# A change to a kernel

A Trainium2 kernel in raw Bass. Each change is traced through the code before it is run; then its result is given, and at the end why.

## The inputs

From the reference program:

~~~python
kernel_name = 'mk_seq_postln_d1_jaxref_r8_41af75'
~~~

The reference program's inputs, by name, type and shape:

~~~text
L0_attn_hidden_states: float32 [8, 512, 128]
L0_attn_W_in: float32 [512, 128]
L0_attn_conv_w: float32 [256, 4]
L0_attn_conv_b: float32 [256]
L0_attn_log_dt: float32 [256]
L0_attn_log_A_real: float32 [256, 8]
L0_attn_A_imag: float32 [256, 8]
L0_attn_C_re: float32 [256, 8]
L0_attn_C_im: float32 [256, 8]
L0_attn_D: float32 [256]
L0_attn_W_out: float32 [128, 256]
L0_ffn_gate_w: float32 [8, 128]
L0_ffn_gate_b: float32 [8]
L0_ffn_expert_bias: float32 [8]
L0_ffn_w1: float32 [8, 128, 512]
L0_ffn_b1: float32 [8, 512]
L0_ffn_w2: float32 [8, 512, 128]
L0_ffn_b2: float32 [8, 128]
~~~

## The kernel

This version passes the check below. Parts that the changes do not touch are left out, as marked.

~~~python
import math
from contextlib import ExitStack
import numpy as np
import concourse.bass as bass
from concourse import mybir
F32 = mybir.dt.float32
I32 = mybir.dt.int32
U32 = mybir.dt.uint32
ALU = mybir.AluOpType
ACT = mybir.ActivationFunctionType
AX = mybir.AxisListType
P = 128
BATCH, SEQ, DM = 8, 512, 128
CHAN, STATES, TAPS = 256, 8, 4
EXPERTS, DFF = 8, 512
TOKENS = BATCH * SEQ
CHUNK = P
CHUNKS = SEQ // CHUNK
TILES = TOKENS // P
PAIRS = TILES // 2
GH = 8
GROUPS = CHAN // GH
LAGS = CHUNKS - 1
SCOLS = LAGS * BATCH
KLEN = CHUNK + 1
KROW = 2 * CHUNK
BLOCKS = TILES + EXPERTS - 1
REGION = TOKENS + P
QUADS = TILES // 4
# ... lines 30 to 32 left out
FCH = DFF // P
# ... lines 34 to 40 left out
X_BANKS, Z_BANKS = (0, 1, 4, 5), (2, 3, 6, 7)
A_BATCH = 4
XPAD = TAPS - 1
EARLY = 14
ROWS_RING, OUT_RING, STAGE_RING, DEEP = 12, 8, 4, 4
X1_RING = 8
def wait_past(engine, semaphore, count):
    if not isinstance(count, int) or count > 0:
        engine.wait_ge(semaphore, count)
def wait_apart(engine, semaphore, count):
# ... lines 51 to 57 stand in the diff
    toeplitz = bass.AP(kext.tensor, 0, [[1, P], [KROW, CHAN], [1, CHUNK]])
# ... lines 59 to 72 stand in the diff
        CR = sb("CR", [P, GROUPS * KLEN])
        TR = sb("TR", [P, T_SLOTS * GH * CHUNK])
        RE = sb("RE", [P, 4096 + 3840])
        RW, EN = RE[:, 0:4096], RE[:, 4096:]
        Btab = BR[:, :].rearrange("p (m r n g) -> p m r n g", m=3, r=2, g=GROUPS)
        Ctab = CR[:, :].rearrange("p (g j) -> p g j", g=GROUPS)
# ... lines 79 to 82 left out
        decay_row = RW[:, 0:2048]
        turns_row = RW[:, 2048:4096]
        decay = RE[:, 0:3 * 2048].rearrange("p (m c) -> p m c", m=LAGS)
        XT = sb("XT", [P, A_BATCH, XPAD + SEQ])
        Win = sb("Win", [P, 2 * CHAN])
# ... lines 88 to 94 stand in the diff
        sm = EN[:, 2048:2816].rearrange("p (i g) -> p i g", i=24)
        smt = EN[:, 3584:3584 + 2 * GROUPS].rearrange("p (i g) -> p i g", i=2)
        quarter = sb("quarter", [P, 1])
        tau = sb("tau", [P, LAGS])
        jrow = EN[:, 2976:2976 + KLEN]
        phase = sb("phase", [P, 1])
        epscol = sb("epscol", [P, 1])
        mask16 = sb("mask16", [P, 2 * GH])
        mask8 = sb("mask8", [P, GH])
        Kx = TR[:, 4096:4096 + 2 * KROW].rearrange("p (j c) -> p j c", j=2)
        dskip = sb("dskip", [P, 2])
        ident = sb("ident", [P, P])
# ... lines 107 to 131 stand in the diff
        pos = late(216, 4 * X1_RING, U32).rearrange("p (s k) -> p s k", s=X1_RING)
        posf = late(44, 4)
        tail = late(48, EXPERTS, I32)
        ebase = late(56, EXPERTS)
        free_row = late(64, EXPERTS)
        total = late(72, EXPERTS)
        brow = late(352, BLOCKS + 1)
        bexpf = late(136, BLOCKS + 1)
        bexp = late(176, BLOCKS + 1, I32)
        cnt = late(80, 4 * EXPERTS).rearrange("p (i e) -> p i e", e=EXPERTS)
# ... lines 142 to 149 stand in the diff
        B2 = CR[:, 0:1024].rearrange("p (e d) -> p e d", e=EXPERTS)
        rows_home = X[:, :, :].rearrange("p c t -> p (c t)")
        XS = rows_home[:, 0:ROWS_RING * ROW].rearrange("p (s c) -> p s c", s=ROWS_RING)
        F = rows_home[:, 2048:2048 + OUT_RING * DM].rearrange("p (s c) -> p s c", s=OUT_RING)
        stage_home = Z[:, :, :].rearrange("p t c -> p (t c)")
# ... lines 155 to 164 stand in the diff
        s_win = sem("w_in_loaded")
        s_cw = sem("conv_loaded")
        s_late = sem("late_weights_loaded")
# ... lines 168 to 173 stand in the diff
        s_wx = sem("conv_weights_ready")
        s_const = sem("constants_ready")
        s_pstep = sem("pool_step")
# ... lines 177 to 197 left out
        s_xb = sem("x_biased")
# ... lines 199 to 212 left out
        s_v = sem("states_ready")
        s_y = sem("group_done")
        s_yc = sem("mixer_output_copied")
# ... lines 216 to 235 stand in the diff
        s_pl = sem("places_step")
        s_oh = sem("one_hot_ready")
        s_cp = sem("counts_ready")
        s_pos = sem("positions_ready")
        s_be2 = sem("block_experts_ready")
        s_sc = [sem(f"rows_dispatched{k}") for k in range(X1_RING)]
        s_rconst = sem("routing_constants_ready")
# ... lines 243 to 248 left out
        s_b1 = sem("first_biases_loaded")
# ... lines 250 to 262 left out
        def block_of(step, behind):
            n = step - behind
            return n if 0 <= n < BLOCKS else None
# ... lines 266 to 276 stand in the diff
        block = ctx.enter_context(nc.Block(no_gpsimd_drain=True))
        @block.sync
        def _(sp):
            sp.dma_start(prm[:, :, :], states).then_inc(s_params, 16)
            sp.dma_start(cw_row[:, :], conv_w.rearrange("t c -> (t c)").unsqueeze(0)).then_inc(s_cw, 16)
            for b in range(2, A_BATCH):
                load_batch(sp, b)
            sp.dma_start(cbias[:, :], conv_b.to_broadcast([P, CHAN])).then_inc(s_cb, 16)
            sp.dma_start(dskip[:, :], d_skip).then_inc(s_late, 16)
            sp.dma_start(gwT[:, :], gate_w_t).then_inc(s_late, 16)
            sp.dma_start(gbias[:, 0, :], gate_b.to_broadcast([P, EXPERTS])).then_inc(s_late, 16)
            sp.dma_start(gbias[:, 1, :], expert_bias.to_broadcast([P, EXPERTS])).then_inc(s_late, 16)
            sp.wait_ge(s_dec, 2)
            sp.dma_start(rows_dram[0, :].rearrange("(n g) -> n g", g=GROUPS), sm[0:64, AR, :]).then_inc(s_rows, 16)
            sp.dma_start(rows_dram[1, :].rearrange("(n g) -> n g", g=GROUPS), sm[0:64, TURNS, :]).then_inc(s_rows, 16)
            sp.wait_ge(s_rows, 32)
            sp.dma_start(decay_row, rows_dram[0:1, :].to_broadcast([P, 2048])).then_inc(s_rowl, 16)
            sp.dma_start(turns_row, rows_dram[1:2, :].to_broadcast([P, 2048])).then_inc(s_rowl, 16)
            for b in range(A_BATCH, BATCH):
                sp.wait_ge(s_a, (b - A_BATCH) * 2 + 2)
                load_batch(sp, b)
            sp.wait_ge(s_kx, 3)
            sp.dma_start(kext.rearrange("(j p) c -> p j c", p=P), Kx[:, :, :]).then_inc(s_kd, 16)
            sp.wait_ge(s_kd, 16)
            def load_toeplitz(r, k):
                group = r * T_SLOTS + k
                if not isinstance(r, int):
                    sp.wait_ge(s_tm, group - (T_SLOTS - 1))
# ... lines 305 to 337 stand in the diff
                sp.dma_start(slots_dram[bass.ds(row, P), :], empty_row).then_inc(s_tails, 16)
            w1_rows = w1.rearrange("e d f -> (e d) f")
            last_row = EXPERTS * REGION + (spare - 1) * P
            def load_slots(n, row):
                slot, turn = n % ROWS_RING, n // ROWS_RING
# ... lines 343 to 345 left out
                sp.dma_start(XS[:, slot, :], slots_dram[bass.ds(row, P), :]).then_inc(s_xs[slot], 16)
            def stage_weights(n, e):
                wait_past(sp, s_up, n - (STAGE_RING - 1))
                sp.dma_start(WS[:, n % STAGE_RING, :], w1_rows[bass.ds(e * P, P), :]).then_inc(s_ws[n % STAGE_RING], 16)
# ... lines 350 to 354 left out
            for k in range(X1_RING):
                sp.wait_ge(s_sc[k], QUADS // X1_RING * 64)
# ... lines 357 to 371 left out
        def _(pool):
            nc.gpsimd.memset(XT[:, :, 0:XPAD], 0.0).then_inc(s_pad, 1)
            nc.gpsimd.iota(jrow[:, :], [[1, KLEN]], base=0, channel_multiplier=0, allow_small_or_imprecise_dtypes=True)
            nc.gpsimd.iota(tau[:, :], [[CHUNK, LAGS]], base=CHUNK - 1, channel_multiplier=-1,
                           allow_small_or_imprecise_dtypes=True)\
# ... lines 377 to 379 left out
            nc.gpsimd.affine_select(out=mask16[:, :], in_=mask16[:, :], compare_op=ALU.is_ge, fill=0.0, base=0,
                                    pattern=[[-GH, 2 * GH]], channel_multiplier=1).then_inc(s_pstep, 1)
            pool.wait_ge(s_pstep, 2)
            nc.gpsimd.affine_select(out=mask16[:, :], in_=mask16[:, :], compare_op=ALU.is_ge, fill=0.0, base=GH - 1,
                                    pattern=[[GH, 2 * GH]], channel_multiplier=-1).then_inc(s_pstep, 1)
            pool.wait_ge(s_pstep, 3)
            nc.gpsimd.tensor_tensor(mask8[:, :], mask16[:, 0:GH], mask16[:, GH:2 * GH], ALU.add).then_inc(s_const, 1)
            nc.gpsimd.memset(Sel, 0.0).then_inc(s_sel0, 1)
            nc.gpsimd.memset(Kx[:, :, :], 0.0).then_inc(s_const, 1)
# ... lines 389 to 392 left out
            nc.gpsimd.affine_select(out=ident[:, :], in_=ident[:, :], compare_op=ALU.is_equal, fill=0.0, base=0,
                                    pattern=[[-1, P]], channel_multiplier=1).then_inc(s_const, 1)
            def group_tables(r, k):
# ... lines 396 to 399 left out
                nc.gpsimd.tensor_tensor(
                    BC[:, k, 0:LAGS, :].rearrange("p m (r n) -> p m r n", r=2),
                    Btab[:, :, :, :, one].rearrange("p m r n g -> p m r (n g)"),
                    falls.unsqueeze(2).to_broadcast([P, LAGS, 2, GH * STATES]), ALU.mult).then_inc(s_bc, 1)
# ... lines 404 to 406 left out
            pool.wait_ge(s_a, PAIRS)
            for k in range(2):
                group_tables(0, k)
            with pool.Fori(1, GROUPS // 2) as r:
# ... lines 411 to 426 stand in the diff
            nc.gpsimd.memset(empty_row[:, TOKEN_COL:TOKEN_COL + 1].bitcast(U32), NO_TOKEN).then_inc(s_rconst, 1)
            nc.gpsimd.memset(x1_tokens[:, :, TOKEN_COL + 1:], 0.0)
# ... lines 429 to 435 stand in the diff
            nc.gpsimd.memset(before, 1.0).then_inc(s_rconst, 1)
# ... lines 437 to 443 stand in the diff
                wait_apart(pool, s_f7, n + 1)
                pool.indirect_dma_start(
                    out_rows, bass.IndirectOffsetOnAxis(XS[:, n % ROWS_RING, TOKEN_COL:TOKEN_COL + 1].bitcast(U32), 0),
                    F[:, slot, :], None, bounds_check=TOKENS - 1, oob_is_err=False).then_inc(s_out[slot], 16)
        @block.scalar
        def _(act):
            act.dma_start(Win[:, :], w_in_t).then_inc(s_win, 16)
# ... lines 451 to 456 left out
            nc.scalar.activation(sm[:, TH, :], sm[:, AR, :], ACT.Tanh, scale=0.5).then_inc(s_tanh, 1)
            act.wait_ge(s_ang, 1)
            nc.scalar.activation(smt[:, :, :], smt[:, :, :], ACT.Sin, scale=TWO_PI).then_inc(s_sin1, 1)
            def c_decay(groups):
                for g in groups:
                    last = nc.scalar.activation(Ctab[:, g, :], jrow[:, :], ACT.Exp, scale=sm[:, AR, g:g + 1])
                last.then_inc(s_ce, 1)
# ... lines 464 to 467 left out
            nc.scalar.activation(sm[:, T4, :], sm[:, T3, :], ACT.Sqrt).then_inc(s_hyp, 1)
            def keep_z(i, k):
                n = i * 4 + k
                act.wait_ge(s_a, n + 1)
                nc.scalar.activation(z_pairs[:, :, k % 2, :, bass.ds(i * 2 + k // 2, 1)].rearrange("p c j b -> p j (c b)"),
                                     bank[Z_BANKS[k]][:, :].rearrange("p (j c) -> p j c", j=2), ACT.Copy).then_inc(s_z, 1)
# ... lines 474 to 509 left out
            act.wait_ge(s_xb, PAIRS - 4)
# ... lines 511 to 514 left out
            act.wait_ge(s_xb, PAIRS)
            silu_x(0, slice(BATCH - 2, BATCH))
            def group_input(r, k):
                g = r * 2 + k
                wait_past(act, s_tm, g - 1)
                nc.scalar.activation(XG[:, k, :, :], X[:, bass.ds(g * GH, GH), :], ACT.Copy).then_inc(s_xg, 1)
            def group_product(r, k):
                g = r * 2 + k
                wait_past(act, s_y, g - 1)
# ... lines 524 to 530 stand in the diff
                group_input(0, k)
            for r in range(1, GROUPS // T_SLOTS):
                silu_x(r, slice(BATCH - 2, BATCH))
            act.wait_ge(s_x, 2 * (GROUPS // T_SLOTS))
            act.wait_ge(s_z, PAIRS)
# ... lines 536 to 545 left out
            with act.Fori(1, GROUPS // 2 - 1) as r:
                groups_and_gate(r)
            for k in range(2):
                group_product(GROUPS // 2 - 1, k)
# ... lines 550 to 588 stand in the diff
                row = act.value_load(tail[0:1, e:e + 1], min_val=0, max_val=EXPERTS * REGION - P)
                act.dma_start(slots_dram[bass.ds(row, P), :], empty_row).then_inc(s_tails, 16)
            def copy_slots(step):
                n = block_of(step, 0)
                if n is not None:
                    act.wait_ge(s_ep, n + 1)
                    wait_past(act, s_up, n - (DEEP - 1))
                    nc.scalar.activation(XsT[:, n % DEEP, :], bank[4 + n % 2][:, 0:P], ACT.Copy).then_inc(s_ext, 1)
# ... lines 597 to 603 left out
            def bias_and_relu(step, experts):
                n = block_of(step, 1)
                if n is not None:
                    slot = n % DEEP
                    act.wait_ge(s_up, n + 1)
                    wait_past(act, s_dn, n - (DEEP - 1))
                    for c in range(FCH):
                        last = nc.scalar.activation(HT[:, slot, c * P:c * P + P], bank[n % 4][:, c * P:c * P + P], ACT.Relu,
                                                    bias=B1[:, bass.ds(experts[n % 4] * FCH + c, 1)])
                    last.then_inc(s_ht, 1)
            act.wait_ge(s_b1, 16)
# ... lines 615 to 623 left out
        def _(dve):
# ... lines 625 to 630 left out
            ts = nc.vector.tensor_scalar
            stt = nc.vector.scalar_tensor_tensor
# ... lines 633 to 650 left out
            def bias(i, k):
# ... lines 652 to 657 left out
            def state_turns(i, step):
                lag = tau[:, LAG_ORDER[i] - 1:LAG_ORDER[i]]
                for half in range(2):
                    row = turns_row[:, half * 1024:half * 1024 + 1024]
# ... lines 662 to 733 left out
            def c_turns(half):
                for g in range(half * 16, half * 16 + 16):
                    last = ts(turnsC[:, g, :], jrow[:, :], sm[:, TURNS, g:g + 1], sm[:, PHI, g:g + 1], ALU.mult, ALU.add)
# ... lines 737 to 766 left out
            bias(2, 0)
            state_turns(1, 3)
            bias(2, 1)
            dve.wait_ge(s_const, 2)
# ... lines 771 to 777 stand in the diff
            state_turns(2, 0)
            state_turns(2, 1)
            bias(2, 2)
            state_turns(2, 2)
            bias(2, 3)
# ... lines 783 to 785 left out
            def states(r, k):
                g = r * 2 + k
                dve.wait_ge(s_s, g + 1)
                wait_past(dve, s_y, g - 1)
# ... lines 790 to 792 left out
            def output(r, k):
                g = r * 2 + k
                group = X[:, bass.ds(g * GH, GH), :].rearrange("p h t -> p (h t)")
                gates = Z[:, bass.ds(g * GH, GH), :].rearrange("p h t -> p (h t)")
                dve.wait_ge(s_zs, r + 1)
# ... lines 798 to 803 stand in the diff
            with dve.Fori(1, GROUPS // 2) as r:
                states(r, 0)
# ... lines 806 to 883 stand in the diff
            done(tt(c(0), free_row, ebase, ALU.subtract))
            done(ts(c(1), c(0), 1.0 / P, (P - 1.0) / P - 0.5 + 0.5 / P, ALU.mult, ALU.add))
            done(ts(c(1), c(1), MAGIC, MAGIC, ALU.add, ALU.subtract))
            done(nc.vector.tensor_tensor_scan(c(2), ones[:, 0:1].to_broadcast([P, EXPERTS]), c(1), 0.0, ALU.mult, ALU.add))
# ... lines 888 to 901 left out
            def residual(n):
# ... lines 903 to 905 left out
                tt(F[:, slot, :], bank[6 + n % 2][:, 0:P], XS[:, n % ROWS_RING, 0:DM], ALU.add).then_inc(s_f1, 1)
            def scale_of(n):
                slot = n % DEEP
                dve.wait_ge(s_f5, n + 1)
                nc.vector.reciprocal(ers[:, slot:slot + 1], esd[:, slot:slot + 1]).then_inc(s_f6, 1)
# ... lines 911 to 915 left out
            def normalize(n):
                slot, deep = n % OUT_RING, n % DEEP
                dve.wait_ge(s_f6, n + 1)
                ts(F[:, slot, :], F[:, slot, :], emv[:, deep, 0:1], ers[:, deep:deep + 1], ALU.subtract, ALU.mult)\
                  .then_inc(s_f7, 1)
# ... lines 921 to 942 left out
        def _(pe):
            mm = nc.tensor.matmul
            def project(i, k):
                n = i * 4 + k
                batch = i * 2 + k // 2
# ... lines 948 to 953 left out
                for j in range(2):
# ... lines 955 to 960 left out
                    last = mm(bank[Z_BANKS[k]][:, j * CHAN:(j + 1) * CHAN], XT[:, slot, at:at + CHUNK], Win[:, CHAN:],
# ... lines 962 to 975 left out
            for q in range(4):
                for strip in range(4):
                    for half in range(2):
                        g = half * 16 + strip * 4 + q
                        last = mm(bank[4 + half][strip * 32:strip * 32 + 32, 0:CHUNK], Sel[:, g, :], Ctab[:, g, 0:CHUNK],
# ... lines 981 to 984 left out
            def mix(r, k):
# ... lines 986 to 992 left out
                for lag in range(LAGS):
                    cols = SCOLS - lag * BATCH
                    last = mm(out_s[:, :, lag * BATCH:], BC[:, k % 2, lag, :], xg[:, :, 0:cols], start=(lag == 0),
                              stop=(lag == LAGS - 1))
                last.then_inc(s_s, 1)
                pe.wait_ge(s_t[k], (r + 1) * 16)
                wait_past(pe, s_yt, g - 1)
                for h in range(GH):
                    at, part = h // 4 * P, h % 4 * TILES
                    last = mm(yt[part:part + TILES, at:at + P], xg[:, h, :], Tring[:, k, h, :], start=True, stop=True)
                last.then_inc(s_tm, 1)
            def finish(r, k):
# ... lines 1005 to 1013 left out
                mm(y[:, 0:GH * TILES].rearrange("p (h t) -> p h t", h=GH)[:, :, BATCH:], BC[:, slot, LAGS, :],
                   V[:, slot, :, :], start=False, stop=True).then_inc(s_y, 1)
            pe.wait_ge(s_z, PAIRS)
            pe.wait_ge(s_kx, 2)
            pe.wait_ge(s_const, 3)
            mix(0, 0)
            for k in range(1, T_SLOTS):
                mix(0, k)
                finish(0, k - 1)
            with pe.Fori(1, GROUPS // T_SLOTS) as r:
# ... lines 1024 to 1092 stand in the diff
                n = block_of(step, 0)
                if n is not None:
                    pe.wait_ge(s_xs[n % ROWS_RING], (n // ROWS_RING + 1) * 16)
                    wait_past(pe, s_ext, n - 1)
                    nc.tensor.transpose(bank[4 + n % 2][:, 0:P], XS[:, n % ROWS_RING, 0:DM], ident[:, :]).then_inc(s_ep, 1)
            def up(step):
                n = block_of(step, 1)
                if n is not None:
# ... lines 1101 to 1104 left out
                    for c in range(FCH):
                        last = mm(bank[n % 4][:, c * P:c * P + P], WS[:, stage, c * P:c * P + P], XsT[:, n % DEEP, :],
                                  start=True, stop=True)
                    last.then_inc(s_up, 1)
            def down(step, experts):
                n = block_of(step, 2)
                if n is not None:
# ... lines 1112 to 1114 left out
                    for c in range(FCH):
                        last = mm(bank[6 + n % 2][:, 0:P], HT[:, n % DEEP, c * P:c * P + P],
                                  W2[:, e, c * DM:(c + 1) * DM].rearrange("p e d -> p (e d)"),
                                  start=(c == 0), stop=(c == FCH - 1))
                    last.then_inc(s_dn, 1)
            experts = ()
            for step in range(BLOCKS + 2):
                transpose_slots(step)
                up(step)
# ... lines 1124 to 1131 stand in the diff
    from concourse import mybir as _mybir
    from concourse.bass_utils import run_bass_kernel_spmd as _run
    a = {name: _np.asarray(value) for name, value in inputs.items()}
    def by_group(x):
        return x.reshape((GH, GROUPS) + x.shape[1:]).swapaxes(0, 1).reshape(x.shape)
    def by_state(x):
        x = x.reshape(GH, GROUPS, STATES).transpose(0, 2, 1).reshape(GH * STATES, GROUPS)
        return _np.concatenate([x, x])
# ... lines 1140 to 1146 stand in the diff
        "conv_b": by_group(a["L0_attn_conv_b"])[None],
        "states": _np.stack([by_state(x) for x in (
# ... lines 1149 to 1155 stand in the diff
        "w1": a["L0_ffn_w1"],
        "b1": a["L0_ffn_b1"].reshape(EXPERTS, FCH, P).transpose(2, 0, 1).reshape(P, EXPERTS * FCH),
        "w2": a["L0_ffn_w2"],
        "b2": a["L0_ffn_b2"],
# ... lines 1160 to 1170 left out
~~~

## The check

Each version is built for the chip and then run in the instruction-level simulator with its race detector on. The run must end, and the outputs must be finite and agree with the reference within bounds. A version can fail by a data race, a semaphore race, a deadlock, NaN or inf, wrong values, a read of memory that it has not written, or a refusal by the build. The simulator fills memory that was never written with NaN and refuses most reads of bytes that still belong to an earlier tile.

## Change 1, to the kernel above

~~~diff
--- before.py
+++ after.py
@@ -51,7 +51,7 @@
     if not isinstance(count, int) or count > 0:
         engine.wait_ge(semaphore, count)
         engine.nop(nofuse=True)
-def build(nc, hidden, hidden_t, w_in_t, conv_w, conv_b, states, d_skip, w_out_t, gate_w_t,
+def build(nc, hidden_t, w_in_t, conv_w, conv_b, states, d_skip, w_out, gate_w_t,
           gate_b, expert_bias, w1, b1, w2, b2, out):
     kext = nc.dram_tensor("kernel_rows", [CHAN, KROW], F32).ap()
     rows_dram = nc.dram_tensor("decay_and_turns", [2, GH * STATES * GROUPS], F32).ap()
@@ -59,14 +59,16 @@
     spare = BLOCKS - TILES
     slots_dram = nc.dram_tensor("dispatched_rows", [EXPERTS * REGION + spare * P, ROW], F32).ap()
     out_rows = out.rearrange("b l d -> (b l) d")
-    hidden_rows = hidden.rearrange("b l d -> (b l) d")
     ctx = ExitStack()
     with ctx:
         def sb(name, shape, dt=F32):
             return ctx.enter_context(nc.sbuf_tensor(name, shape, dt))
         def sem(name):
             return ctx.enter_context(nc.semaphore(name))
-        bank = [ctx.enter_context(nc.psum_tensor(f"bank{i}", [P, 512], F32)) for i in range(8)]
+        banks = ctx.enter_context(nc.psum_tensor("banks", [P, 8 * 512], F32))
+        bank = [banks[:, i * 512:(i + 1) * 512] for i in range(8)]
+        def backwards(i, at, count):
+            return bass.AP(banks[:, :].tensor, i * 512 + at, [[8 * 512, P], [CHUNK, count], [-1, CHUNK]])
         X = sb("X", [P, CHAN, TILES])
         Z = sb("Z", [P, CHAN, TILES])
         BR = sb("BR", [P, 3 * 4096])
@@ -88,7 +90,7 @@
         Wx = sb("Wx", [P, TAPS, CHAN])
         cbias = sb("cbias", [P, CHAN])
         BC = Wx[:, :, :].rearrange("p t c -> p (t c)").rearrange("p (k m c) -> p k m c", k=2, m=4)
-        V = XT[:, 0:2, 0:GH * SCOLS].rearrange("p k (h c) -> p k h c", h=GH)
+        V = Win[:, 0:2 * GH * SCOLS].rearrange("p (k h c) -> p k h c", k=2, h=GH)
         cw_row = TR[0:1, 5120:5120 + TAPS * CHAN]
         one_row = TR[0:1, 6144:6144 + P]
         prm = EN[:, 2816:2976].rearrange("p (i g) -> p i g", i=5)
@@ -107,25 +109,24 @@
         LATE = 2048 + 384
         before = CR[:, LATE:LATE + P]
         ones = CR[:, LATE + P:LATE + 2 * P]
-        WoT = CR[:, LATE + 256:LATE + 512].rearrange("p (j d) -> p j d", j=2)
+        w_out_d = cbias[:, :]
+        centre = sb("centre", [P, DM + EXPERTS])
+        Wo = Wx[:, :, :].rearrange("p t c -> p (t c)")[:, 0:2 * (DM + EXPERTS)].rearrange("p (j c) -> p j c", j=2)
         gwT = sb("gwT", [P, EXPERTS])
-        gbias = sb("gbias", [P, 2, EXPERTS])
+        gbias = sb("gbias", [P, 3, EXPERTS])
         XG = EN[:, 2816:3328].rearrange("p (k h t) -> p k h t", k=2, h=GH)
         YT = EN[:, 3328:3840].rearrange("p (k c) -> p k c", k=2)
-        GT = RW[:, 1024:2048].rearrange("p (k c) -> p k c", k=4)
-        HR = EN[:, 2048:2560].rearrange("p (k c) -> p k c", k=4)
-        X1T = RW[:, 2560:3072].rearrange("p (k c) -> p k c", k=4)
-        R = RW[:, 3072:4096].rearrange("p (s k c) -> p s k c", s=2, k=4)
+        GT = RW[:, 0:2048].rearrange("p (s k c) -> p s k c", s=2, k=4)
+        square = RW[:, 2048:2048 + DM]
         X1 = TR[:, 0:4 * X1_RING * ROW].rearrange("p (s k c) -> p s k c", s=X1_RING, k=4)
         x1_tokens = TR[:, 0:4 * X1_RING * ROW].rearrange("p (t c) -> p t c", c=ROW)
         empty_row = TR[:, 4 * X1_RING * ROW:(4 * X1_RING + 1) * ROW]
-        st = sb("st", [P, 4, 6])
-        mv = sb("mv", [P, 4, 2])
-        sd = sb("sd", [P, 4])
-        rs = sb("rs", [P, 2, 2, 4])
+        ssq = sb("ssq", [P, 2, 4])
+        sd = sb("sd", [P, 2, 4])
+        rs = sb("rs", [P, 2, 4])
         LG = EN[:, 3712:3744].rearrange("p (k e) -> p k e", k=4)
-        top = EN[:, 3744:3776].rearrange("p (k e) -> p k e", k=4)
-        IDX = CR[:, LATE + 512:LATE + 544].bitcast(U32).rearrange("p (j c) -> p j c", c=8)
+        first = EN[:, 3744:3776].rearrange("p (k e) -> p k e", k=4)
+        top = EN[:, 3776:3784].rearrange("p (i k) -> p i k", i=2)
         def late(at, shape, dt=F32):
             view = CR[:, LATE + 768 + at:LATE + 768 + at + shape]
             return view if dt == F32 else view.bitcast(dt)
@@ -142,8 +143,8 @@
         erow = late(256, EXPERTS)
         bstart = late(264, BLOCKS + 1)
         first_row = late(304, BLOCKS + 1, I32)
-        OH = EN[:, 0:32].rearrange("p (k e) -> p k e", e=EXPERTS)
-        place = EN[:, 32:64].rearrange("p (k e) -> p k e", e=EXPERTS)
+        OH = EN[:, 0:64].rearrange("p (s k e) -> p s k e", s=2, e=EXPERTS)
+        place = EN[:, 64:96].rearrange("p (k e) -> p k e", e=EXPERTS)
         bcmp = EN[:, 768:768 + (BLOCKS + 1) * EXPERTS].rearrange("p (b e) -> p b e", e=EXPERTS)
         W2 = BR[:, 4096:8192].rearrange("p (e q) -> p e q", e=EXPERTS)
         B1 = BR[:, 8192:8192 + EXPERTS * FCH]
@@ -155,10 +156,10 @@
         WS = stage_home[:, 0:STAGE_RING * DFF].rearrange("p (s c) -> p s c", s=STAGE_RING)
         HT = stage_home[:, 2048:2048 + DEEP * DFF].rearrange("p (s c) -> p s c", s=DEEP)
         XsT = stage_home[:, 4096:4096 + DEEP * P].rearrange("p (s c) -> p s c", s=DEEP)
-        est = sb("est", [P, DEEP, 6])
-        emv = sb("emv", [P, DEEP, 2])
-        esd = sb("esd", [P, DEEP])
-        ers = sb("ers", [P, DEEP])
+        est = stage_home[:, 4608:4608 + DEEP * 6].rearrange("p (s c) -> p s c", s=DEEP)
+        emv = stage_home[:, 4640:4640 + DEEP * 2].rearrange("p (s c) -> p s c", s=DEEP)
+        esd = stage_home[:, 4648:4648 + DEEP]
+        ers = stage_home[:, 4652:4652 + DEEP]
         x_pairs = X[:, :, :].rearrange("p c (h j b) -> p c h j b", h=2, b=BATCH)
         z_pairs = Z[:, :, :].rearrange("p c (h j b) -> p c h j b", h=2, b=BATCH)
         s_params = sem("params_loaded")
@@ -168,6 +169,11 @@
         s_xt = [sem(f"batch_loaded{k}") for k in range(A_BATCH)]
         s_pad = sem("padding_zeroed")
         s_wo = sem("output_weights_loaded")
+        s_ctr = sem("centring_ready")
+        s_gwp = sem("gate_weights_centred")
+        s_gw = sem("gate_weights_copied")
+        s_wop = sem("output_weights_extended")
+        s_wox = sem("output_weights_copied")
         s_one = sem("ones_ready")
         s_cwb = sem("conv_weights_broadcast")
         s_cb = sem("conv_bias_loaded")
@@ -216,20 +222,12 @@
         s_tp = sem("gated_transposed")
         s_gt = sem("gated_t_copied")
         s_o = sem("mixer_projected")
-        s_hr = [sem(f"residual_loaded{k}") for k in range(4)]
-        s_r = sem("residual_added")
-        s_st = sem("stats_ready")
-        s_mv = sem("moments_ready")
+        s_sq = sem("squares_summed")
         s_sd = sem("deviation_ready")
         s_rs = sem("scale_ready")
-        s_rc = sem("reciprocal_ready")
         s_x1 = sem("x1_ready")
-        s_xp = sem("x1_transposed")
-        s_x1t = sem("x1_t_copied")
-        s_lp = sem("logits_summed")
         s_lg = sem("logits_ready")
         s_top = sem("maxima_ready")
-        s_ix = sem("indices_ready")
         s_empty = sem("spare_blocks_emptied")
         s_tail = sem("tail_rows_ready")
         s_tails = sem("tails_emptied")
@@ -266,11 +264,17 @@
         def table_values(engine, which, n, last):
             return nc.values_load_multi_w_load_instructions(
                 which[0:1, n:n + 4], engines=[engine.engine], min_val=0, max_val=last)[1]
+        def projected(slot, k):
+            at = (k % 2) * (DM + EXPERTS)
+            return bank[2 + slot * 2 + k // 2][:, at:at + DM + EXPERTS]
+        def all_projected(slot, first_col, cols):
+            pair = banks[:, (2 + slot * 2) * 512:(4 + slot * 2) * 512].rearrange("p (b c) -> p b c", b=2)
+            return pair[:, :, 0:2 * (DM + EXPERTS)].rearrange("p b (k c) -> p b k c", k=2)[:, :, :, first_col:first_col + cols]
         def quad_of(step, behind):
             n = step - behind
             if not 0 <= n < QUADS:
                 return None
-            return n, n % 2, n % X1_RING, n // X1_RING
+            return n, n % 2, (n + A_BATCH) % BATCH
         def load_batch(queue, b):
             slot = b % A_BATCH
             queue.dma_start(XT[:, slot, XPAD:], hidden_t[:, b, :]).then_inc(s_xt[slot], 16)
@@ -305,33 +309,28 @@
                 sp.dma_start(Tring[:, k, :, :], toeplitz[:, bass.ds(group * GH, GH), :]).then_inc(s_t[k], 16)
             for k in range(T_SLOTS):
                 load_toeplitz(0, k)
+            sp.wait_ge(s_xb, PAIRS)
+            sp.dma_start(w_out_d, w_out).then_inc(s_wo, 16)
             with sp.Fori(1, GROUPS // T_SLOTS) as r:
                 for k in range(T_SLOTS):
                     load_toeplitz(r, k)
-            def load_residual(r, k):
-                if not isinstance(r, int):
-                    sp.wait_ge(s_r, r)
-                row = (r * CHUNKS + k) * P
-                sp.dma_start(HR[:, k, :], hidden_rows[bass.ds(row, P), :]).then_inc(s_hr[k], 16)
-            sp.wait_ge(s_y, GROUPS)
-            for k in range(4):
-                load_residual(0, k)
-            sp.dma_start(WoT, w_out_t.rearrange("(j p) d -> p j d", p=P)).then_inc(s_wo, 16)
             def load_weights(e):
                 one = bass.ds(e, 1)
                 sp.dma_start(W2[:, one, :].rearrange("p e (c d) -> p (e c) d", c=FCH),
                              w2[one, :, :].rearrange("e (c p) d -> p (e c) d", p=P)).then_inc(s_ew, 16)
                 sp.dma_start(B2[:, one, :].rearrange("p e f -> p (e f)"), b2[one, :].to_broadcast([P, DM]))\
                   .then_inc(s_ew, 16)
+            sp.wait_ge(s_y, GROUPS)
+            sp.dma_start(B1, b1).then_inc(s_b1, 16)
+            load_weights(0)
+            with sp.Fori(1, EXPERTS) as r:
+                load_weights(r)
             sp.wait_ge(s_rconst, 1)
             sp.dma_start(slots_dram[EXPERTS * REGION:, :].rearrange("(n p) c -> p n c", p=P),
                          empty_row.unsqueeze(1).to_broadcast([P, spare, ROW])).then_inc(s_empty, 16)
-            sp.dma_start(B1, b1).then_inc(s_b1, 16)
-            load_weights(0)
-            with sp.Fori(1, QUADS) as r:
-                for k in range(4):
-                    load_residual(r, k)
-                load_weights(r)
+            for n in range(QUADS - A_BATCH):
+                sp.wait_ge(s_o, n * 4 + 4)
+                load_batch(sp, n)
             sp.wait_ge(s_tail, 1)
             for e in range(0, EXPERTS, 2):
                 row = sp.value_load(tail[0:1, e:e + 1], min_val=0, max_val=EXPERTS * REGION - P)
@@ -411,16 +410,16 @@
                 for k in range(2):
                     group_tables(r, k)
             def dispatch(s):
-                at = quad_of(s, 3)
+                at = quad_of(s, 0)
                 if at:
-                    n, slot, ring, turn = at
+                    n, slot, batch = at
                     wait_apart(pool, s_pos, n + 1)
                     wait_apart(pool, s_x1, n + 1)
                     if n == 0:
                         pool.wait_ge(s_rconst, 2)
                     for k in range(4):
-                        pool.indirect_dma_start(slots_dram, bass.IndirectOffsetOnAxis(pos[:, ring, k:k + 1], 0),
-                                                X1[:, ring, k, :], None).then_inc(s_sc[ring], 16)
+                        pool.indirect_dma_start(slots_dram, bass.IndirectOffsetOnAxis(pos[:, batch, k:k + 1], 0),
+                                                X1[:, batch, k, :], None).then_inc(s_sc[batch], 16)
             pool.wait_ge(s_yc, GROUPS)
             nc.gpsimd.memset(empty_row, 0.0).then_inc(s_pstep, 1)
             pool.wait_ge(s_pstep, 5)
@@ -429,7 +428,7 @@
             nc.gpsimd.iota(x1_tokens[:, :, TOKEN_COL].bitcast(U32), [[P, TILES]], base=0, channel_multiplier=1)\
               .then_inc(s_rconst, 1)
             nc.gpsimd.memset(ones, 1.0)
-            nc.gpsimd.iota(erow, [[1, EXPERTS]], base=0, channel_multiplier=0, allow_small_or_imprecise_dtypes=True)
+            nc.gpsimd.iota(erow, [[-1, EXPERTS]], base=EXPERTS, channel_multiplier=0, allow_small_or_imprecise_dtypes=True)
             nc.gpsimd.iota(ebase, [[REGION, EXPERTS]], base=0, channel_multiplier=0, allow_small_or_imprecise_dtypes=True)
             nc.gpsimd.iota(free_row, [[REGION, EXPERTS]], base=0, channel_multiplier=0, allow_small_or_imprecise_dtypes=True)
             nc.gpsimd.iota(brow, [[1, BLOCKS + 1]], base=0, channel_multiplier=0, allow_small_or_imprecise_dtypes=True)
@@ -437,7 +436,7 @@
             pool.wait_ge(s_rconst, 3)
             nc.gpsimd.affine_select(out=before, in_=before, compare_op=ALU.is_gt, fill=0.0, base=0, pattern=[[1, P]],
                                     channel_multiplier=-1).then_inc(s_rconst, 1)
-            for s in range(QUADS + 3):
+            for s in range(QUADS):
                 dispatch(s)
             for n in range(BLOCKS):
                 slot = n % OUT_RING
@@ -524,7 +523,7 @@
                 nc.scalar.activation(BC[:, k, LAGS, :], Ctab[:, bass.ds(g, 1), 1:KLEN].rearrange("p g j -> p (g j)"),
                                      ACT.Copy).then_inc(s_cc, 1)
                 act.wait_ge(s_tm, g + 1)
-                later_first = bass.AP(bank[k][:, :].tensor, CHUNK - 1, [[512, P], [CHUNK, 2], [-1, CHUNK]])
+                later_first = backwards(k, CHUNK - 1, 2)
                 nc.scalar.activation(YT[:, k, :].rearrange("p (j u) -> p j u", j=2), later_first, ACT.Copy).then_inc(s_yt, 1)
             act.wait_ge(s_x, GROUPS // T_SLOTS + 1)
             for k in range(2):
@@ -550,39 +549,34 @@
             def copy_gated(s):
                 at = quad_of(s, 0)
                 if at:
-                    n, slot, ring, turn = at
+                    n, slot, batch = at
+                    wait_past(act, s_o, n * 4 - 4)
                     for j in range(2):
                         act.wait_ge(s_tp, n * 4 + (j * 2 + 2))
-                        wait_past(act, s_o, n * 4 + (j * 2 - 2))
-                        nc.scalar.activation(GT[:, j * 2:j * 2 + 2, :].rearrange("p k c -> p (k c)"), bank[j][:, :],
+                        nc.scalar.activation(GT[:, slot, j * 2:j * 2 + 2, :].rearrange("p k c -> p (k c)"), bank[j],
                                              ACT.Copy).then_inc(s_gt, 1)
+            def squares(s):
+                at = quad_of(s, 1)
+                if at:
+                    n, slot, batch = at
+                    wait_past(act, s_rs, n - 1)
+                    for k in range(4):
+                        act.wait_ge(s_o, n * 4 + k + 1)
+                        wait_past(act, s_sq, n * 4 + k)
+                        nc.scalar.activation(square, projected(slot, k)[:, 0:DM], ACT.Square,
+                                             accum_out=ssq[:, slot, k:k + 1]).then_inc(s_sq, 1)
             def deviation(s):
                 at = quad_of(s, 1)
                 if at:
-                    n, slot, ring, turn = at
-                    act.wait_ge(s_mv, n + 1)
-                    nc.scalar.activation(sd[:, :], mv[:, :, 1], ACT.Sqrt, bias=epscol[:, :]).then_inc(s_sd, 1)
-            def normalize(s):
-                at = quad_of(s, 1)
-                if at:
-                    n, slot, ring, turn = at
-                    act.wait_ge(s_rs, n + 1)
-                    for k in range(4):
-                        last = nc.scalar.activation(X1[:, ring, k, 0:DM], R[:, slot, k, :], ACT.Identity,
-                                                    scale=rs[:, slot, 0, k:k + 1], bias=rs[:, slot, 1, k:k + 1])
-                    last.then_inc(s_x1, 1)
-            def copy_x1(s):
-                at = quad_of(s, 2)
-                if at:
-                    n, slot, ring, turn = at
-                    act.wait_ge(s_xp, n + 1)
-                    nc.scalar.activation(X1T.rearrange("p k c -> p (k c)"), bank[3][:, :], ACT.Copy).then_inc(s_x1t, 1)
+                    n, slot, batch = at
+                    act.wait_ge(s_sq, n * 4 + 4)
+                    nc.scalar.activation(sd[:, slot, :], ssq[:, slot, :], ACT.Sqrt, scale=1.0 / DM, bias=epscol[:, :])\
+                      .then_inc(s_sd, 1)
             act.wait_ge(s_yc, GROUPS)
-            for s in range(QUADS + 3):
+            for s in range(QUADS + 1):
                 copy_gated(s)
-                copy_x1(s)
+                squares(s)
                 deviation(s)
-                normalize(s)
             act.wait_ge(s_rconst, 1)
             act.wait_ge(s_tail, 1)
             for e in range(1, EXPERTS, 2):
@@ -771,7 +765,7 @@
             dve.wait_ge(s_late, 64)
             dve.wait_ge(s_kp, 1)
             for j in range(2):
-                nc.vector.tensor_copy(Kx[:, j, 0:CHUNK], bass.AP(bank[4 + j][:, :].tensor, CHUNK - 1, [[512, P], [-1, CHUNK]]))\
+                nc.vector.tensor_copy(Kx[:, j:j + 1, 0:CHUNK], backwards(4 + j, CHUNK - 1, 1))\
                   .then_inc(s_kx, 1)
             dve.wait_ge(s_kx, 2)
             tt(Kx[:, :, CHUNK - 1], Kx[:, :, CHUNK - 1], dskip[:, :], ALU.add).then_inc(s_kx, 1)
@@ -798,6 +792,10 @@
                 dve.wait_ge(s_y, g + 1)
                 tt(group, bank[4 + k][:, 0:GH * TILES], gates, ALU.mult).then_inc(s_yc, 1)
             dve.wait_ge(s_a, PAIRS)
+            dve.wait_ge(s_const, 3)
+            dve.wait_ge(s_late, 64)
+            ts(centre[:, 0:DM], ident[:, :], 1.0 / DM, None, ALU.subtract).then_inc(s_ctr, 1)
+            tt(gbias[:, 2, :], gbias[:, 0, :], gbias[:, 1, :], ALU.add).then_inc(s_ctr, 1)
             states(0, 0)
             states(0, 1)
             output(0, 0)
@@ -806,78 +804,72 @@
                 output(r - 1, 1)
                 states(r, 1)
                 output(r, 0)
+            dve.wait_ge(s_gwp, 1)
+            nc.vector.tensor_copy(centre[:, DM:], bank[2][:, 0:EXPERTS]).then_inc(s_gw, 1)
             output(GROUPS // 2 - 1, 1)
-            def norm(s):
-                at = quad_of(s, 1)
-                if at:
-                    n, slot, ring, turn = at
-                    dve.wait_ge(s_o, n * 4 + 4)
-                    for k in range(4):
-                        dve.wait_ge(s_hr[k], (n + 1) * 16)
-                    wait_past(dve, s_x1, n - 1)
-                    tt(R[:, slot, :, :].rearrange("p k c -> p (k c)"), bank[2][:, :], HR.rearrange("p k c -> p (k c)"),
-                       ALU.add).then_inc(s_r, 1)
-                    dve.wait_ge(s_r, n + 1)
-                    for k in range(4):
-                        last = nc.vector.bn_stats(st[:, k, :], R[:, slot, k, :])
-                    last.then_inc(s_st, 1)
-                    wait_apart(dve, s_st, n + 1)
-                    for k in range(4):
-                        last = nc.vector.bn_aggr(mv[:, k, :], st[:, k, :])
-                    last.then_inc(s_mv, 1)
+            dve.wait_ge(s_wop, 1)
+            nc.vector.tensor_copy(Wo.rearrange("p j c -> p (j c)"), bank[3][:, 0:2 * (DM + EXPERTS)])\
+              .then_inc(s_wox, 1)
             def scale(s):
                 at = quad_of(s, 1)
                 if at:
-                    n, slot, ring, turn = at
+                    n, slot, batch = at
                     dve.wait_ge(s_sd, n + 1)
-                    nc.vector.reciprocal(rs[:, slot, 0, :], sd[:, :]).then_inc(s_rc, 1)
-                    dve.wait_ge(s_rc, n + 1)
-                    stt(rs[:, slot, 1, :], mv[:, :, 0], -1.0, rs[:, slot, 0, :], ALU.mult, ALU.mult).then_inc(s_rs, 1)
+                    nc.vector.reciprocal(rs[:, slot, :], sd[:, slot, :]).then_inc(s_rs, 1)
+            def each_expert(a):
+                return a.unsqueeze(2).to_broadcast([P, 4, EXPERTS])
             def choose(s):
+                at = quad_of(s, 1)
+                if at:
+                    n, slot, batch = at
+                    dve.wait_ge(s_o, n * 4 + 4)
+                    dve.wait_ge(s_rs, n + 1)
+                    tt(LG.rearrange("p (b k) e -> p b k e", b=2), all_projected(slot, DM, EXPERTS),
+                       rs[:, slot, :].rearrange("p (b k) -> p b k", b=2).unsqueeze(3).to_broadcast([P, 2, 2, EXPERTS]),
+                       ALU.mult).then_inc(s_lg, 1)
+                    dve.wait_ge(s_lg, n * 2 + 1)
+                    tt(LG, LG, gbias[:, 2, :].unsqueeze(1).to_broadcast([P, 4, EXPERTS]), ALU.add).then_inc(s_lg, 1)
+                    dve.wait_ge(s_lg, n * 2 + 2)
+                    nc.vector.tensor_reduce(top[:, 0, :], LG, AX.X, ALU.max).then_inc(s_top, 1)
+                    dve.wait_ge(s_top, n * 4 + 1)
+                    tt(first, LG, each_expert(top[:, 0, :]), ALU.is_equal).then_inc(s_top, 1)
+                    dve.wait_ge(s_top, n * 4 + 2)
+                    tt(first, first, erow.unsqueeze(1).to_broadcast([P, 4, EXPERTS]), ALU.mult).then_inc(s_top, 1)
+                    dve.wait_ge(s_top, n * 4 + 3)
+                    nc.vector.tensor_reduce(top[:, 1, :], first, AX.X, ALU.max).then_inc(s_top, 1)
+                    dve.wait_ge(s_top, n * 4 + 4)
+                    tt(OH[:, slot, :, :], first, each_expert(top[:, 1, :]), ALU.is_equal).then_inc(s_oh, 1)
+            def normalize_quad(s):
+                at = quad_of(s, 1)
+                if at:
+                    n, slot, batch = at
+                    tt(X1[:, batch, :, 0:DM].rearrange("p (b k) c -> p b k c", b=2), all_projected(slot, 0, DM),
+                       rs[:, slot, :].rearrange("p (b k) -> p b k", b=2).unsqueeze(3).to_broadcast([P, 2, 2, DM]),
+                       ALU.mult).then_inc(s_x1, 1)
+            def places(s):
                 at = quad_of(s, 2)
                 if at:
-                    n, slot, ring, turn = at
-                    dve.wait_ge(s_lp, n + 1)
-                    tt(LG[:, :, :], bank[4][:, 0:32].rearrange("p (k e) -> p k e", k=4),
-                       gbias[:, 0, :].unsqueeze(1).to_broadcast([P, 4, EXPERTS]), ALU.add).then_inc(s_lg, 1)
-                    dve.wait_ge(s_lg, n * 2 + 1)
-                    tt(LG[:, :, :], LG[:, :, :], gbias[:, 1, :].unsqueeze(1).to_broadcast([P, 4, EXPERTS]), ALU.add)\
-                      .then_inc(s_lg, 1)
-                    wait_apart(dve, s_lg, n * 2 + 2)
-                    for k in range(4):
-                        last = nc.vector.max(top[:, k, :], LG[:, k, :])
-                    last.then_inc(s_top, 1)
-                    wait_apart(dve, s_top, n + 1)
-                    for k in range(4):
-                        last = nc.vector.max_index(IDX[:, k, :], top[:, k, :], LG[:, k, :])
-                    last.then_inc(s_ix, 1)
-                    dve.wait_ge(s_ix, n + 1)
-                    tt(OH, IDX[:, :, 0].unsqueeze(2).to_broadcast([P, 4, EXPERTS]),
-                       erow.unsqueeze(1).to_broadcast([P, 4, EXPERTS]), ALU.is_equal).then_inc(s_oh, 1)
-            def places(s):
-                at = quad_of(s, 3)
-                if at:
-                    n, slot, ring, turn = at
+                    n, slot, batch = at
                     dve.wait_ge(s_cp, n + 1)
-                    counted = bank[5][:, 0:32].rearrange("p (k e) -> p k e", k=4)
+                    wait_past(dve, s_pl, n * 5)
+                    counted = bank[6 + slot][:, 0:32].rearrange("p (k e) -> p k e", k=4)
                     tt(place, counted, free_row.unsqueeze(1).to_broadcast([P, 4, EXPERTS]), ALU.add).then_inc(s_pl, 1)
-                    nc.vector.tensor_reduce(total, bank[6][:, 0:32].rearrange("p (k e) -> p e k", k=4), AX.X, ALU.add)\
+                    nc.vector.tensor_reduce(total, bank[6 + slot][:, 32:64].rearrange("p (k e) -> p e k", k=4), AX.X, ALU.add)\
                       .then_inc(s_pl, 1)
                     dve.wait_ge(s_pl, n * 5 + 2)
-                    tt(place, place, OH, ALU.mult).then_inc(s_pl, 1)
+                    tt(place, place, OH[:, slot, :, :], ALU.mult).then_inc(s_pl, 1)
                     tt(free_row, free_row, total, ALU.add).then_inc(s_pl, 1)
                     dve.wait_ge(s_pl, n * 5 + 4)
                     nc.vector.tensor_reduce(posf, place, AX.X, ALU.add).then_inc(s_pl, 1)
                     dve.wait_ge(s_pl, n * 5 + 5)
-                    nc.vector.tensor_copy(pos[:, ring, :], posf).then_inc(s_pos, 1)
+                    nc.vector.tensor_copy(pos[:, batch, :], posf).then_inc(s_pos, 1)
             dve.wait_ge(s_yc, GROUPS)
-            for s in range(QUADS + 3):
-                norm(s)
+            dve.wait_ge(s_rconst, 4)
+            for s in range(QUADS + 2):
+                scale(s)
+                choose(s)
+                normalize_quad(s)
                 places(s)
-                scale(s)
-                if s == 2:
-                    dve.wait_ge(s_rconst, 4)
-                choose(s)
             dve.wait_ge(s_pl, QUADS * 5)
             c = lambda i: cnt[:, i, :]
             nc.vector.tensor_copy(tail, free_row).then_inc(s_tail, 1)
@@ -1024,69 +1016,62 @@
                 for k in range(T_SLOTS):
                     mix(r, k)
                     finish(r, k - 1)
+            pe.wait_ge(s_ctr, 2)
+            pe.wait_ge(s_late, 64)
+            mm(bank[2][:, 0:EXPERTS], centre[:, 0:DM], gwT[:, :], start=True, stop=True).then_inc(s_gwp, 1)
             finish(GROUPS // T_SLOTS - 1, T_SLOTS - 1)
-            pe.wait_ge(s_late, 64)
+            pe.wait_ge(s_gw, 1)
+            pe.wait_ge(s_wo, 16)
+            for j in range(2):
+                last = mm(bank[3][:, j * (DM + EXPERTS):(j + 1) * (DM + EXPERTS)], w_out_d[:, j * P:j * P + P], centre[:, :],
+                          start=True, stop=True)
+            last.then_inc(s_wop, 1)
             pe.wait_ge(s_yc, GROUPS)
             def transpose_gated(s):
                 at = quad_of(s, 0)
                 if at:
-                    n, slot, ring, turn = at
+                    n, slot, batch = at
                     for k in range(4):
                         wait_past(pe, s_gt, n * 2 + (k // 2 - 1))
                         for j in range(2):
                             at = (k % 2) * 256 + j * P
-                            last = nc.tensor.transpose(bank[k // 2][:, at:at + P], X[:, j * P:j * P + P, n + k * BATCH],
+                            last = nc.tensor.transpose(bank[k // 2][:, at:at + P], X[:, j * P:j * P + P, batch + k * BATCH],
                                                        ident[:, :])
                         last.then_inc(s_tp, 1)
             def output_projection(s):
                 at = quad_of(s, 1)
                 if at:
-                    n, slot, ring, turn = at
-                    wait_past(pe, s_r, n)
-                    if isinstance(n, int) and n == 0:
-                        pe.wait_ge(s_wo, 16)
+                    n, slot, batch = at
+                    wait_past(pe, s_x1, n - 1)
+                    wait_past(pe, s_sq, (n - 1) * 4)
+                    pe.wait_ge(s_wox, 1)
+                    pe.wait_ge(s_xt[batch % A_BATCH], 32 + 16 * (batch < A_BATCH))
                     for k in range(4):
                         pe.wait_ge(s_gt, n * 2 + (k // 2 + 1))
+                        at = XPAD + k * CHUNK
+                        mm(projected(slot, k), XT[:, batch % A_BATCH, at:at + CHUNK], centre[:, :], start=True, stop=False)
                         for j in range(2):
-                            last = mm(bank[2][:, k * DM:k * DM + DM], GT[:, k, j * P:j * P + P], WoT[:, j, :],
-                                      start=(j == 0), stop=(j == 1))
+                            last = mm(projected(slot, k), GT[:, slot, k, j * P:j * P + P], Wo[:, j, :], start=False,
+                                      stop=(j == 1))
                         last.then_inc(s_o, 1)
-            def transpose_x1(s):
+            def count(s):
                 at = quad_of(s, 2)
                 if at:
-                    n, slot, ring, turn = at
-                    pe.wait_ge(s_x1, n + 1)
-                    wait_past(pe, s_x1t, n)
-                    for k in range(4):
-                        last = nc.tensor.transpose(bank[3][:, k * P:k * P + P], X1[:, ring, k, 0:DM], ident[:, :])
-                    last.then_inc(s_xp, 1)
-            def logits(s):
-                at = quad_of(s, 2)
-                if at:
-                    n, slot, ring, turn = at
-                    pe.wait_ge(s_x1t, n + 1)
-                    wait_past(pe, s_lg, n * 2)
-                    for k in range(4):
-                        last = mm(bank[4][:, k * EXPERTS:(k + 1) * EXPERTS], X1T[:, k, :], gwT[:, :], start=True, stop=True)
-                    last.then_inc(s_lp, 1)
-            def count(s):
-                at = quad_of(s, 3)
-                if at:
-                    n, slot, ring, turn = at
+                    n, slot, batch = at
                     pe.wait_ge(s_oh, n + 1)
-                    if isinstance(n, int) and n == 0:
-                        pe.wait_ge(s_rconst, 4)
+                    wait_past(pe, s_pl, (n - 1) * 5)
                     flat = lambda a: a.rearrange("p k e -> p (k e)")
-                    mm(bank[5][:, 0:32], before[:, :], flat(OH), start=True, stop=False)
+                    hot = OH[:, slot, :, :]
+                    counted = bank[6 + slot]
+                    mm(counted[:, 0:32], before[:, :], flat(hot), start=True, stop=False)
                     for m in range(1, 4):
-                        mm(bank[5][:, m * EXPERTS:32], ones[:, :], flat(OH[:, 0:4 - m, :]), start=False, stop=(m == 3))
-                    mm(bank[6][:, 0:32], ones[:, :], flat(OH), start=True, stop=True).then_inc(s_cp, 1)
-            for s in range(QUADS + 3):
+                        mm(counted[:, m * EXPERTS:32], ones[:, :], flat(hot[:, 0:4 - m, :]), start=False, stop=(m == 3))
+                    mm(counted[:, 32:64], ones[:, :], flat(hot), start=True, stop=True).then_inc(s_cp, 1)
+            pe.wait_ge(s_rconst, 4)
+            for s in range(QUADS + 2):
                 output_projection(s)
+                transpose_gated(s)
                 count(s)
-                transpose_gated(s)
-                transpose_x1(s)
-                logits(s)
             pe.wait_ge(s_ew, 32 * EXPERTS)
             pe.wait_ge(s_be2, 1)
             def transpose_slots(step):
@@ -1124,8 +1109,8 @@
                 if step % 4 == 2 and step - 2 < BLOCKS:
                     experts = table_values(pe, bexp, step - 2, EXPERTS - 1)
                 down(step, experts)
-_ORDER = ("hidden", "hidden_t", "w_in_t", "conv_w", "conv_b", "states", "d_skip",
-          "w_out_t", "gate_w_t", "gate_b", "expert_bias", "w1", "b1", "w2", "b2")
+_ORDER = ("hidden_t", "w_in_t", "conv_w", "conv_b", "states", "d_skip",
+          "w_out", "gate_w_t", "gate_b", "expert_bias", "w1", "b1", "w2", "b2")
 def kernel(**inputs):
     import numpy as _np
     import concourse.bacc as _bacc
@@ -1140,7 +1125,6 @@
     hidden = a["L0_attn_hidden_states"]
     w_in = a["L0_attn_W_in"]
     laid = {
-        "hidden": hidden,
         "hidden_t": hidden.transpose(2, 0, 1),
         "w_in_t": _np.concatenate([by_group(w_in[:CHAN]), by_group(w_in[CHAN:])]).T,
         "conv_w": by_group(a["L0_attn_conv_w"]).T,
@@ -1149,7 +1133,7 @@
             _np.broadcast_to(a["L0_attn_log_dt"][:, None], (CHAN, STATES)), a["L0_attn_log_A_real"],
             a["L0_attn_A_imag"], a["L0_attn_C_re"], a["L0_attn_C_im"])], axis=1),
         "d_skip": by_group(a["L0_attn_D"]).reshape(2, P).T,
-        "w_out_t": by_group(a["L0_attn_W_out"].T),
+        "w_out": by_group(a["L0_attn_W_out"].T).T,
         "gate_w_t": a["L0_ffn_gate_w"].T,
         "gate_b": a["L0_ffn_gate_b"][None],
         "expert_bias": a["L0_ffn_expert_bias"][None],
~~~

### Trace

1. Hunks in order.
- `build` loses `hidden`; PSUM becomes one tensor `banks` [128, 4096], with `backwards` at partition step 4096.
- `V` moves from `XT` to `Win[:, 0:384]`. New names: `w_out_d` (on `cbias`), `centre` [128,136], `Wo` (on `Wx`, 272 columns), `gbias` row 2, two-slot `GT` and `OH`, `square`, `ssq`, `first`, `top`. `est`..`ers` move into `Z`.
- New semaphores: `s_ctr`, `s_gwp`, `s_gw`, `s_wop`, `s_wox`, `s_sq`.
- `projected(slot,k)` lies in banks 2..5; `quad_of` gives `batch = (n+4) % 8`.
- SP: `w_out` load after `s_xb`, weight loop, batches 0..3 reloaded into `XT`.
- Pool: dispatch by `batch`; `erow` = 8..1.
- ACT: `copy_gated`, `squares`, `deviation`.
- DVE: `centre`, `Wo`, `choose`, `normalize_quad`, `places` on banks 6+slot.
- PE: three setup matmuls, a three-matmul projection, `count`.

2. Is `cbias` free for `w_out`? SP has `sp.wait_ge(s_xb, PAIRS)` before the DMA. The lines of `bias` are left out. PE reads it after `pe.wait_ge(s_wo, 16)`, and one DMA feeds `s_wo`. ACT's waits `s_xb >= PAIRS` show that 16 is reachable before the mixer starts.

3. `V` on `Win`: 2·8·24 = 384 of 512 columns. `project` is the last reader of `Win`, and `dve.wait_ge(s_a, PAIRS)` stands before `states(0, 0)`. With `V` gone from `XT`, batches 4..7 stay in slots 0..3, and n = 0..3 asks for batches 4..7. This closes.

4. Setup matmul into `bank[2][:, 0:8]`. It is issued after all `mix` trips and before the last `finish`. The lines that choose the bank of `out_s` are left out. The Toeplitz product uses banks k (ACT reads `backwards(k, ...)`) and `y` uses banks 4+k. If `out_s` lives in banks 2+k with k = g%2, group 30 uses bank 2, and `finish` for group 30 has already been issued and consumed `V`. DVE copies it after `s_gwp >= 1`, between `output(15,0)` and `output(15,1)`. No cycle arises: `s_gwp` comes before the last `finish` on PE, and PE waits for `s_gw` after it.

5. `Wo` overlays `BC` slot 0 (columns 0..271 of 1024). The DVE write follows `output(15, 1)`, which waits `s_y >= 32`, so every PE read of `BC` has completed. The `bank[3][:, 0:272]` matmuls follow `s_gw >= 1`, an increment issued on DVE after `states(15,1)`. The first projection into banks 2 and 3 waits `s_wox >= 1`, after both copies.

6. Values. `centre[:, 0:128]` = I − 1/128 is symmetric, and `centre[:, 128:]` = C·gwT. `Wo[j]` = W_out[:, channels j]ᵀ·centre, shape [128,136]. The projection gives the centred residual plus the centred mixer output, and unscaled logits. Sqrt(ssq/128 + eps) is the deviation. Multiplying by `rs` gives x1 and the logits. `first` holds 8−e at the maxima; its maximum picks the lowest e and is at least 1, so `OH` is one-hot. `X1[:, batch]` keeps the token column 128·(4·batch+k)+p.

7. Accumulation bits. k = 0 and 1 share bank 2 at columns 0..135 and 136..271. The group of k = 0 ends before `start=True` of k = 1, and the Trainium skill, PSUM — Partial Sum Buffer, states that this flag clears bits and keeps data. In `count`, the matmul on columns 32..63 starts after the group on 0..31 has stopped. Data survives in both.

8. `XT` reload. n = 0: SP waits `s_o >= 4`, loads batch 0 into slot 0, and `s_xt[0]` goes 32 → 48. PE at n = 4 (batch 0) waits 32+16 = 48; at n = 0..3 it waits 32. Last: n = 3 waits `s_o >= 16` and serves n = 7. `s_o` reaches 4 without any of these loads.

9. `GT` and banks 0/1. `copy_gated` n = 2 writes slot 0 after `s_o >= 4`, the end of projection 0. Transposes n = 1, k = 0 wait `s_gt >= 1`; k = 2 waits 2. Both are closed by counts.

10. Banks 2..5 between ACT and PE within a quad. `squares` for n = 0, k = 0 waits `act.wait_ge(s_o, n * 4 + k + 1)`, so 1, then reads `bank[2][:, 0:128]` on all partitions. PE at k = 1 waits `s_gt >= n*2 + 1` = 1, met already at k = 0, and writes `bank[2][:, 136:272]` with three matmuls, incrementing `s_o` to 2 only at their end. PE's only `s_sq` wait is `(n - 1) * 4`, which is −4 and skipped.

11. Does anything else hold ACT back until k = 1 is done? ACT runs `copy_gated(1)` before `squares` at s = 1. It waits `s_tp >= 1*4 + 2` = 6 and then 8. PE's loop at s = 1 issues `output_projection(1)` (n = 0, all four k) and only then `transpose_gated(1)`, which raises `s_tp` from 4 to 8. The Trainium skill, TensorE: Matmul & The Clock Gate, states that matmuls start and end in program order, and that a transpose is a matmul. So for n = 0 the projection has fully landed before any square. The same chain holds for n = 1..6: n = 6 runs at s = 7 behind `s_tp >= 30`.

12. Last trip, s = 8. `quad_of(8, 0)` is `None` since `QUADS` = 8, so `copy_gated(8)` emits nothing. `squares(8)` has n = 7, slot 1, banks 4 and 5. Its waits at k = 0 are `s_rs >= 6`, `s_o >= 29`, `s_sq >= 28`. `s_o` = 29 is the end of k = 0 only. ACT then reads `bank[4][:, 0:128]` while PE runs the three k = 1 matmuls into `bank[4][:, 136:272]`, whose wait `s_gt >= 15` passed long before. Likewise k = 2 (`s_o >= 31`) reads bank 5 against PE's k = 3 writes. No printed wait orders these pairs. The PSUM page cited in step 7 warns that a different address in the same bank and quadrant still collides, and says to guard by bank. This is an unordered pair of engines on one bank.

13. ACT against DVE on these banks. `choose` waits `s_rs >= n+1`, which follows `s_sd`, which follows `s_sq >= 4n+4`; all squares of the quad come first. PE reuses the slot at n+2 after `s_x1 >= n+1` and `s_sq >= 4(n+1)`.

14. Banks 6+slot and `OH`. `count` n = 2 waits `s_pl >= 5`, the end of `places` 0. `OH` slot 0 is rewritten in `choose` n = 2 (s = 3), after `places` 0 (s = 2) waited `s_cp >= 1`. `free_row` is read after `s_pl >= 5n`. Dispatch increments each `s_sc[batch]` four times to 64, equal to `QUADS // X1_RING * 64`. No wait cycle appears: `count` n needs `s_oh` from projection n, issued a step earlier.

15. Weighing. Arithmetic, semaphore counts and reloads close in steps 2–9, 13 and 14. The one open place is step 12: on the last quad ScalarE's read of banks 4 and 5 and TensorE's writes to other columns of the same banks have no ordering on any schedule. Space grows little on balance and no operand breaks a printed rule. The forecast is a PSUM bank conflict reported as a data race; a pass follows only if the detector tracks PSUM by bytes alone.

Verdict before the run: it fails with a data race (chance of passing: 25 in 100).

### Result

The version failed with a data race.

~~~text
PsumBankConflict: PSUM bank conflict (core 0): Activation READ(banks) and the earlier PE WRITE(banks) both use PSUM bank 4, partitions 0-31, and nothing orders them: the earlier instruction is PE instruction #829 and engine Activation is only synchronized with PE instructions through #826.
Prior Instruction I-6884 :  PE Matmult out=[dt.float32@banks_set+2184:[[4096, 128], [1, 136]]] in=[dt.float32@Wx_set+136:[[1024, 128], [1, 136]], dt.float32@RE_set+1408:[[7936, 128], [1, 128]]] start_tensor_calc=False stop_tensor_calc=True tile_size=(128, 128) tile_position=(0, 0)  update:S[mixer_projected]++1
Current Instruction I-2320 : ACT Activation wait:S[squares_summed]>=28 out=[dt.float32@RE_set+2048:[[7936, 128], [1, 128]], dt.float32@ssq_set+4:[[8, 128], [1, 1]]] in=[dt.float32@banks_set+2048:[[4096, 128], [1, 128]], 0, 1, 0] func=ActivationFunctionType.Square  update:S[squares_summed]++1
~~~

## Trying a fix

Step 12 found this: `squares_summed`>=28 and `ssq_set+4` mark n = 7, k = 0, reading bank 4 at 2048, while PE's k = 1 product writes 2184. The wait must cover both tiles of a bank: counts 30 and 32, not 29 to 32.

~~~diff
--- before.py
+++ after.py
@@ -562,5 +562,5 @@
                     wait_past(act, s_rs, n - 1)
                     for k in range(4):
-                        act.wait_ge(s_o, n * 4 + k + 1)
+                        act.wait_ge(s_o, n * 4 + k // 2 * 2 + 2)
                         wait_past(act, s_sq, n * 4 + k)
                         nc.scalar.activation(square, projected(slot, k)[:, 0:DM], ACT.Square,
~~~

For k = 0 and 1 the wait now covers both products of the first bank, and for k = 2 and 3 both of the second, so no square reads a bank that TensorE still writes. PE needs only squares of quad n - 2 before these increments, so no cycle arises. The remaining risk is a fault after the last quad, in the expert stage with its moved statistics, which the failing run may never have reached. Chance of passing: 82 in 100.

The patched version passed the check.

The run confirms that waiting for the whole bank cures the reported conflict, and the check finds no other fault in the simulator; the patched version was not run on a chip. It adds no order beyond the need. For the last quad the square of k = 0 can no longer overlap the k = 1 products, nor k = 2 those of k = 3, an overlap that was the fault. The printed code shows no other place to mend.

## Why change 1 failed

The rule that decides the case is in the Trainium skill, PSUM — Partial Sum Buffer: two engines that access one bank and quadrant at the same time collide even at disjoint columns. When the accesses do overlap, a chip raises `PSUM_COLLISION`, and the reader can get wrong data (not run).

Before the change ACT read no projected output: DVE read `bank[2]` in `norm`, after `s_o >= n * 4 + 4`, when all four tiles were written.

The trace in hindsight. Steps 10 to 12 decided it, and they hold: the staggered stage hid the short wait for quads 0..6 and exposed it on the last one. The bank 5 pair named in step 12 is not reported, but the repair covers it, since k = 2 now waits for 32 instead of 31.

Steps 2 and 4 rested on left-out lines, `bias` and the bank of `out_s`, the latter by assumption; step 15 still counted them as closed. The patched version passes with those places unchanged, which settles them in the simulator only. The message also settles the doubt in step 15: between two engines the detector tracks PSUM by bank and partition range.

To carry over. When several matmul outputs are packed into one PSUM bank, check that each access by another engine is ordered against every write to the same bank and quadrant, not only against those to its own columns. Either side may be the one that waits: the reader for the later writes, as here, or a later write for the reader. Trace the last trip of a staggered loop separately, since a skipped stage takes its waits with it.
